# Key-projection block: four transpose banks, one shared bank for small PSUM results, a first context load in four column pieces; token-block pair loops rolled back into one loop per engine

A Trainium2 kernel in raw Bass, reviewed for correctness before it was run.

## The reference

~~~python
import numpy as np
import jax
import jax.numpy as jnp
def _softmax(x, axis=-1):
    return jax.nn.softmax(x, axis=axis)
def _gelu(x):
    return jax.nn.gelu(x, approximate=True)
def _silu(x):
    return jax.nn.silu(x)
def _sigmoid(x):
    return jax.nn.sigmoid(x)
def _layernorm(x, axis=-1, eps=1e-05):
    m = jnp.mean(x, axis=axis, keepdims=True)
    v = jnp.var(x, axis=axis, keepdims=True)
    return (x - m) / jnp.sqrt(v + eps)
def _scatter_add(tgt, idx, src, axis=0):
    return tgt.at[idx].add(src)
def _segment_sum(src, seg, n):
    return jax.ops.segment_sum(src, seg, n)
kernel_name = 'mk_flamingo_gated_d1_seqx_r2_6e1307'
def setup_inputs(seed: int=0):
    np.random.seed(seed)
    _w = jnp.asarray
    def _rec_inputs():
        import jax
        import jax.numpy as jnp
        _rk = jax.random.key(seed)
        x = -7.109e-05 + 0.9999 * jax.random.normal(jax.random.fold_in(_rk, 1), (4, 1024, 2048), jnp.float32)
        _lenS = 1024 - jax.random.randint(jax.random.fold_in(_rk, 7), (4,), 0, max(1, 1024 // 4) + 1, jnp.int32)
        _lenS2 = 64 - jax.random.randint(jax.random.fold_in(_rk, 8), (4,), 0, max(1, 64 // 4) + 1, jnp.int32)
        _ctx_4096P = jax.random.normal(jax.random.fold_in(_rk, 11), (4, 16, 2048), jnp.float32)
        _ctx_4096c = jax.random.dirichlet(jax.random.fold_in(_rk, 511), 0.3 * jnp.ones((16,), jnp.float32), (4, 64))
        _ctx_4096t = jnp.einsum('bsk,bkd->bsd', _ctx_4096c, _ctx_4096P)
        _ctx_4096t = _ctx_4096t * jax.lax.rsqrt(jnp.mean(jnp.square(_ctx_4096t)) + 1e-12) * 0.953939
        ctx_4096 = -2.6191e-05 + 0.999952 * (_ctx_4096t + 0.3 * jax.random.normal(jax.random.fold_in(_rk, 611), (4, 64, 2048), jnp.float32))
        _g = jax.random.normal(jax.random.fold_in(_rk, 9001), (2, 1), jnp.float32)
        _g = jnp.sign(_g) * jnp.maximum(jnp.abs(_g), 1.0) + (_g == 0) * 1.0
        g_xattn = _g[0]
        g_ffn = _g[1]
        return (x, ctx_4096, g_xattn, g_ffn)
    x, ctx_4096, g_xattn, g_ffn = _rec_inputs()
    def _L0_xattn_setup():
        import jax, jax.numpy as jnp
        import numpy as np
        TEXT_DIM = 2048
        FEATURE_DIM = 2048
        def _xavier_uniform(key, shape):
            fan_in, fan_out = (shape[1], shape[0])
            limit = float(np.sqrt(6.0 / (fan_in + fan_out)))
            return jax.random.uniform(key, shape, jnp.float32, -limit, limit)
        key = jax.random.key(seed)
        k1, k2, k3, k4 = jax.random.split(key, 4)
        text = jax.random.normal(k1, (8, 1024, TEXT_DIM), jnp.float32)
        features = jax.random.normal(k2, (8, 288, FEATURE_DIM), jnp.float32)
        Wq = _xavier_uniform(k3, (FEATURE_DIM, TEXT_DIM))
        bq = jnp.zeros((FEATURE_DIM,), jnp.float32)
        Wk = _xavier_uniform(k4, (FEATURE_DIM, FEATURE_DIM))
        bk = jnp.zeros((FEATURE_DIM,), jnp.float32)
        return {'text': text, 'features': features, 'Wq': Wq, 'bq': bq, 'Wk': Wk, 'bk': bk}
    _L0_xattn_all = _L0_xattn_setup()
    _L0_xattn_in = {k: v for k, v in _L0_xattn_all.items() if k in ('Wq', 'bq', 'Wk', 'bk')}
    del _L0_xattn_all
    def _L0_ffn_setup():
        import jax, jax.numpy as jnp
        import numpy as np
        HID, BOT, RDIM, NSLOT, K, VB = (2048, 64, 48, 512, 8, 128)
        TAU_LOW, TAU_HIGH, EARLY_EXIT = (0.5, 2.0, 0.05)
        def _uncertainty(h, Wu1, bu1, Wu2, bu2):
            var = jnp.var(h, axis=-1)
            log_var = jnp.log1p(var)
            norm_var = log_var / (jnp.mean(log_var) + 1e-06)
            learned = (jax.nn.gelu(h @ Wu1.T + bu1) @ Wu2.T + bu2)[..., 0]
            return jnp.clip(norm_var * 0.5 + jax.nn.sigmoid(learned) * 2.5, 0.0, 5.0)
        key = jax.random.key(seed)
        ks = jax.random.split(key, 12)
        B, S = (2, 1024)
        return {'hidden_states': jax.random.normal(ks[0], (B, S, HID), dtype=jnp.float32), 'Wq': jax.random.normal(ks[1], (BOT, HID), dtype=jnp.float32) / np.sqrt(HID), 'Wr': jax.random.normal(ks[2], (RDIM, BOT), dtype=jnp.float32) / np.sqrt(BOT), 'aux_keys': jax.random.normal(ks[3], (NSLOT, BOT), dtype=jnp.float32) * 0.01, 'aux_values': jax.random.normal(ks[4], (NSLOT, HID), dtype=jnp.float32) * 0.02, 'Wvd': jax.random.normal(ks[5], (VB, HID), dtype=jnp.float32) * 0.1 / np.sqrt(HID), 'Wvu': jax.random.normal(ks[6], (HID, VB), dtype=jnp.float32) * 0.1 / np.sqrt(VB), 'Wu1': jax.random.normal(ks[7], (HID // 4, HID), dtype=jnp.float32) / np.sqrt(HID), 'bu1': jnp.zeros((HID // 4,), dtype=jnp.float32), 'Wu2': jax.random.normal(ks[8], (1, HID // 4), dtype=jnp.float32) * 0.01, 'bu2': jnp.zeros((1,), dtype=jnp.float32), 'gate_w1': jnp.float32(0.5), 'gate_bias': jnp.float32(-1.0), 'log_rel': jnp.zeros((NSLOT,), dtype=jnp.float32)}
    _L0_ffn_all = _L0_ffn_setup()
    _L0_ffn_in = {k: v for k, v in _L0_ffn_all.items() if k in ('Wq', 'Wr', 'aux_keys', 'aux_values', 'Wvd', 'Wvu', 'Wu1', 'bu1', 'Wu2', 'bu2', 'gate_w1', 'gate_bias', 'log_rel')}
    del _L0_ffn_all
    return {'x': x, 'ctx_4096': ctx_4096, 'g_xattn': g_xattn, 'g_ffn': g_ffn, 'L0_xattn_Wq': _L0_xattn_in['Wq'], 'L0_xattn_bq': _L0_xattn_in['bq'], 'L0_xattn_Wk': _L0_xattn_in['Wk'], 'L0_xattn_bk': _L0_xattn_in['bk'], 'L0_ffn_Wq': _L0_ffn_in['Wq'], 'L0_ffn_Wr': _L0_ffn_in['Wr'], 'L0_ffn_aux_keys': _L0_ffn_in['aux_keys'], 'L0_ffn_aux_values': _L0_ffn_in['aux_values'], 'L0_ffn_Wvd': _L0_ffn_in['Wvd'], 'L0_ffn_Wvu': _L0_ffn_in['Wvu'], 'L0_ffn_Wu1': _L0_ffn_in['Wu1'], 'L0_ffn_bu1': _L0_ffn_in['bu1'], 'L0_ffn_Wu2': _L0_ffn_in['Wu2'], 'L0_ffn_bu2': _L0_ffn_in['bu2'], 'L0_ffn_gate_w1': _L0_ffn_in['gate_w1'], 'L0_ffn_gate_bias': _L0_ffn_in['gate_bias'], 'L0_ffn_log_rel': _L0_ffn_in['log_rel']}
def reference(x, ctx_4096, g_xattn, g_ffn, L0_xattn_Wq, L0_xattn_bq, L0_xattn_Wk, L0_xattn_bk, L0_ffn_Wq, L0_ffn_Wr, L0_ffn_aux_keys, L0_ffn_aux_values, L0_ffn_Wvd, L0_ffn_Wvu, L0_ffn_Wu1, L0_ffn_bu1, L0_ffn_Wu2, L0_ffn_bu2, L0_ffn_gate_w1, L0_ffn_gate_bias, L0_ffn_log_rel):
    import jax
    import jax.numpy as jnp
    def _L0_xattn_ref(text, features, Wq, bq, Wk, bk):
        import jax, jax.numpy as jnp
        import numpy as np
        TEXT_DIM = 2048
        FEATURE_DIM = 2048
        def _xavier_uniform(key, shape):
            fan_in, fan_out = (shape[1], shape[0])
            limit = float(np.sqrt(6.0 / (fan_in + fan_out)))
            return jax.random.uniform(key, shape, jnp.float32, -limit, limit)
        Q = jnp.einsum('btx,dx->btd', text, Wq) + bq
        K = jnp.einsum('bpx,dx->bpd', features, Wk) + bk
        scale = 1.0 / jnp.sqrt(jnp.asarray(K.shape[-1], K.dtype))
        scores = jnp.einsum('btd,bpd->btp', Q, K) * scale
        attn = jax.nn.softmax(scores, axis=-1)
        attended = jnp.einsum('btp,bpd->btd', attn, features)
        return attended
    def _L0_ffn_ref(hidden_states, Wq, Wr, aux_keys, aux_values, Wvd, Wvu, Wu1, bu1, Wu2, bu2, gate_w1, gate_bias, log_rel):
        import jax, jax.numpy as jnp
        import numpy as np
        HID, BOT, RDIM, NSLOT, K, VB = (2048, 64, 48, 512, 8, 128)
        TAU_LOW, TAU_HIGH, EARLY_EXIT = (0.5, 2.0, 0.05)
        def _uncertainty(h, Wu1, bu1, Wu2, bu2):
            var = jnp.var(h, axis=-1)
            log_var = jnp.log1p(var)
            norm_var = log_var / (jnp.mean(log_var) + 1e-06)
            learned = (jax.nn.gelu(h @ Wu1.T + bu1) @ Wu2.T + bu2)[..., 0]
            return jnp.clip(norm_var * 0.5 + jax.nn.sigmoid(learned) * 2.5, 0.0, 5.0)
        query = hidden_states @ Wq.T
        rq = query @ Wr.T
        rk = aux_keys @ Wr.T
        router_scores = jnp.einsum('bsr,nr->bsn', rq, rk) / np.sqrt(RDIM) + log_rel
        top_scores, top_idx = jax.lax.top_k(router_scores, K)
        sel_keys = aux_keys[top_idx]
        attn = jnp.einsum('bsd,bskd->bsk', query, sel_keys) / np.sqrt(BOT) + log_rel[top_idx]
        w = jax.nn.softmax(attn, axis=-1)
        sel_vals = aux_values[top_idx]
        aux_out = jnp.einsum('bsk,bskh->bsh', w, sel_vals)
        aux_out = aux_out @ Wvd.T @ Wvu.T
        u = _uncertainty(hidden_states, Wu1, bu1, Wu2, bu2)
        u_norm = jnp.clip((u - TAU_LOW) / (TAU_HIGH - TAU_LOW), 0.0, 1.0)
        gate = jax.nn.sigmoid(gate_w1 * u_norm + gate_bias)
        gate = jnp.where(gate < EARLY_EXIT, 0.0, gate)
        return hidden_states + gate[..., None] * aux_out
    x = x + jnp.tanh(g_xattn[0]) * _L0_xattn_ref(_layernorm(x, axis=-1), ctx_4096, L0_xattn_Wq, L0_xattn_bq, L0_xattn_Wk, L0_xattn_bk)
    x = x + jnp.tanh(g_ffn[0]) * _L0_ffn_ref(_layernorm(x, axis=-1), L0_ffn_Wq, L0_ffn_Wr, L0_ffn_aux_keys, L0_ffn_aux_values, L0_ffn_Wvd, L0_ffn_Wvu, L0_ffn_Wu1, L0_ffn_bu1, L0_ffn_Wu2, L0_ffn_bu2, L0_ffn_gate_w1, L0_ffn_gate_bias, L0_ffn_log_rel)
    return x
_drawn_inputs = setup_inputs
def setup_inputs(seed=0):
    import zlib
    import numpy as np
    out = dict(_drawn_inputs(seed))
    spreads = {'L0_xattn_bq': (0.0, 0.313),
     'L0_xattn_bk': (0.0, 0.8),
     'L0_ffn_bu1': (0.0, 0.8),
     'L0_ffn_log_rel': (0.0, 0.8)}
    factors = {'L0_ffn_Wq': 8.0,
     'L0_ffn_Wr': 8.0,
     'L0_ffn_aux_keys': 8.0,
     'L0_ffn_aux_values': 8.0,
     'L0_ffn_Wvd': 8.0,
     'L0_ffn_Wvu': 8.0,
     'L0_ffn_Wu1': 8.0,
     'L0_ffn_Wu2': 8.0}
    for name, (base, spread) in spreads.items():
        noise = np.random.default_rng([zlib.crc32(name.encode()), seed]).standard_normal(out[name].shape)
        drawn = base * np.exp(spread * noise) if base else spread * noise
        out[name] = jnp.asarray(drawn.astype(out[name].dtype))
    for name, factor in factors.items():
        out[name] = (out[name] * factor).astype(out[name].dtype)
    return out
~~~

## The kernel before

This version passed the check below.

Parts that the change does not touch are left out, as marked.

~~~python
from contextlib import ExitStack
import concourse.bass as bass
from concourse import mybir
P = 128
D = 2048
KC = D // P
BATCH, SEQ, NCTX = 4, 1024, 64
TILES = BATCH * SEQ // P
PAIRS = TILES // 2
CR = BATCH * NCTX
HU = 512
BOT, RDIM, NSLOT, VB, TOPK = 64, 48, 512, 128, 8
QN = 512
GROUPS = KC // 4
UA = 128
UB = HU - UA
QC = 2 * NCTX
BW = QC + BOT + UA
CWN = NCTX + BOT + HU
FFN_RING = 4
OUT_RING = 6
EPS = 1e-5
TAU_LOW, TAU_HIGH, EARLY_EXIT = 0.5, 2.0, 0.05
ATT_SCALE = 1.0 / float(D) ** 0.5
OUT_OF_RANGE = -1.0e30
PICKED = 1.0e30
ALU = mybir.AluOpType
ACT = mybir.ActivationFunctionType
AX = mybir.AxisListType
# ... lines 30 to 40 left out
class Memory:
    def __init__(self, nc, ctx, tag):
        self.nc, self.ctx, self.tag = nc, ctx, tag
    def sb(self, name, shape, dt=F32):
        return self.ctx.enter_context(self.nc.sbuf_tensor(f"{self.tag}_{name}", shape, dt))
    def ps(self, name, shape=(P, QN), dt=F32):
        return self.ctx.enter_context(self.nc.psum_tensor(f"{self.tag}_{name}", list(shape), dt))
    def sem(self, name):
        return self.ctx.enter_context(self.nc.semaphore(f"{self.tag}_{name}"))
def transpose_group(pe, bank, src, g, ident, rows=P):
    for k in range(4):
        c = 4 * g + k
# ... lines 53 to 55 left out
def keys_block(nc, io, scr, keep):
    with ExitStack() as ctx:
        m = Memory(nc, ctx, "ky")
        rows, T, ctxT, KT = keep["rows"], keep["T"], keep["ctxT"], keep["KT"]
        ident, ones, bias = keep["ident"], keep["ones"], keep["bias_cols"]
        crow = [m.sb(f"ctx_rows{r}", [P, D]) for r in range(2)]
        raw = m.sb("bias_rows", [2 * KC, P])
        stats = [m.sb(f"stats{r}", [P, 4, 6]) for r in range(2)]
        mv = [m.sb(f"mv{r}", [P, 2]) for r in range(2)]
        diag = [m.sb(f"diag{r}", [P, P]) for r in range(2)]
        kf = [m.sb(f"key_f32_{u}", [P, CR]) for u in range(2)]
        dot = m.sb("bq_dot", [P, CR])
        bank = [m.ps(f"bank{i}") for i in range(2)]
        kp = [m.ps(f"keys{u}") for u in range(2)]
        ps_row, ps_mu, ps_bias = m.ps("bq_row"), m.ps("mu"), m.ps("bias")
        ctx_in = [m.sem(f"ctx_in{r}") for r in range(2)]
        small_in, ident_zero, ident_done = m.sem("small_in"), m.sem("ident_zero"), m.sem("ident_done")
        diag_done, mu_ready, bias_turned = m.sem("diag_done"), m.sem("mu_ready"), m.sem("bias_turned")
        bias_done = m.sem("bias_done")
        gates_ready, next_hi, next_lo = m.sem("gates_ready"), m.sem("next_hi"), m.sem("next_lo")
        rows_in = [m.sem(f"rows_in{u}") for u in range(2)]
        next_in = keep["wq_in"]
        turned, hi_done, lo_done = m.sem("turned"), m.sem("hi_done"), m.sem("lo_done")
        product, biased, key_hi, key_lo = m.sem("product"), m.sem("biased"), m.sem("key_hi"), m.sem("key_lo")
        dot_done, row_done = m.sem("dot_done"), m.sem("row_done")
        block = ctx.enter_context(nc.Block())
        wk = io["Wk"].rearrange("(t p) d -> t p d", p=P)
        C = 2 * GROUPS
        def load(sp, n, u):
            sp.dma_start(rows[u][:], wk[bass.ds(n, 1)].rearrange("o p d -> p (o d)")).then_inc(rows_in[u], 16)
        @block.sync
        def _(sp):
            for r in range(2):
                sp.dma_start(crow[r][:], io["ctx"][r * P:(r + 1) * P, :]).then_inc(ctx_in[r], 16)
            for u in range(2):
                load(sp, u, u)
            sp.dma_start(scr["ctx"], io["ctx"]).then_inc(keep["ctx_stored"], 16)
            sp.dma_start(raw[0:KC, :], io["bk"].rearrange("(c p) -> c p", p=P)).then_inc(small_in, 16)
            sp.dma_start(raw[KC:2 * KC, :], io["bq"].rearrange("(c p) -> c p", p=P)).then_inc(small_in, 16)
            for dst, src in (("tgx", "g_xattn"), ("tgf", "g_ffn"), ("w1", "gate_w1"), ("gb", "gate_bias"),
                             ("bu2", "bu2")):
                sp.dma_start(keep[dst][:], io[src].broadcast_to([P, 1])).then_inc(small_in, 16)
            with sp.Fori(1, KC // 2) as j:
                for u in range(2):
                    sp.wait_ge(turned, C + GROUPS * (2 * j + u - 1))
                    load(sp, 2 * j + u, u)
            for u in range(2):
                sp.wait_ge(turned, C + GROUPS * (KC + u - 1))
                load_wq(sp, io, rows, next_in, u, u)
        @block.gpsimd
        def _(pool):
            pool.memset(ident[:], 0.0).then_inc(ident_zero, 1)
            pool.memset(ones[:], 1.0).then_inc(ident_done, 1)
            pool.wait_ge(ident_zero, 1)
            pool.affine_select(out=ident[:], in_=ident[:], compare_op=ALU.not_equal, fill=1.0, base=0,
                               pattern=[[-1, P]], channel_multiplier=1).then_inc(ident_done, 1)
        @block.tensor
        def _(pe):
            pe.wait_ge(ident_done, 2)
            for n in range(C):
                if n % GROUPS == 0:
                    pe.wait_ge(ctx_in[n // GROUPS], 16)
                if n >= 2:
                    pe.wait_ge(lo_done, n - 1)
                transpose_group(pe, bank[n % 2], crow[n // GROUPS], n % GROUPS, ident).then_inc(turned, 1)
            for g in range(GROUPS):
                if g == 0:
                    pe.wait_ge(rows_in[0], 16)
                pe.wait_ge(lo_done, C + g - 1)
                transpose_group(pe, bank[g % 2], rows[0], g, ident).then_inc(turned, 1)
            pe.wait_ge(small_in, 16 * 7)
            pe.transpose(ps_bias[:, 0:2 * KC], raw[:], ident[0:2 * KC, 0:2 * KC]).then_inc(bias_turned, 1)
            def body(j, first=False, last=False):
                for u in range(2):
                    n = 2 * j + u
                    if not first:
                        pe.wait_ge(biased, n - 1)
                    for g in range(GROUPS):
                        pe.wait_ge(lo_done, C + GROUPS * n + g + 1)
                        for c in range(4 * g, 4 * g + 4):
                            ins = split_product(pe, kp[u][:, 0:CR], (T[u][0][:, c, :], T[u][1][:, c, :]),
                                                (ctxT[0][:, c, :], ctxT[1][:, c, :]), c == 0, c == KC - 1)
                        if g == GROUPS - 1:
                            ins.then_inc(product, 1)
                        if last and u == 1:
                            continue
                        if g == 0:
                            pe.wait_ge(rows_in[1 - u], 16 * (j + 1 + u))
                        pe.wait_ge(lo_done, C + GROUPS * (n + 1) + g - 1)
                        transpose_group(pe, bank[g % 2], rows[1 - u], g, ident).then_inc(turned, 1)
            body(0, first=True)
            pe.wait_ge(diag_done, 2)
            for r in range(2):
                ins = pe.matmul(ps_mu[:, r * P:(r + 1) * P], ones[:], diag[r][:], start=True, stop=True)
            ins.then_inc(mu_ready, 1)
            with pe.Fori(1, KC // 2 - 1) as j:
                body(j)
            body(KC // 2 - 1, last=True)
            pe.wait_ge(dot_done, KC)
            pe.matmul(ps_row[:, 0:CR], ones[:], dot[:], start=True, stop=True).then_inc(row_done, 1)
        def ctx_part(n, part):
            r, g = n // GROUPS, n % GROUPS
            return ctxT[part][:, 4 * g:4 * g + 4, r * P:(r + 1) * P]
        @block.scalar
        def _(act):
            def parts_hi(n, u):
                for g in range(GROUPS):
                    act.wait_ge(turned, C + GROUPS * n + g + 1)
                    act.activation(T[u][0][:, 4 * g:4 * g + 4, :],
                                   bank[g % 2][:].rearrange("p (k n) -> p k n", k=4),
                                   ACT.Copy).then_inc(hi_done, 1)
            def key_parts(n, u):
                act.wait_ge(biased, n + 1)
                act.activation(KT[0][:, bass.ds(n, 1), :].rearrange("p o n -> p (o n)"), kf[u][:],
                               ACT.Copy).then_inc(key_hi, 1)
            def body(j, last=False):
                for u in range(2):
                    if not (last and u == 1):
                        parts_hi(2 * j + u + 1, 1 - u)
                    key_parts(2 * j + u, u)
                    if last and u == 0:
                        act.wait_ge(next_in[0], 16)
                        act.activation(T[0][0][:].rearrange("p c x -> p (c x)"), rows[0][:],
                                       ACT.Copy).then_inc(next_hi, 1)
            for n in range(C):
                act.wait_ge(turned, n + 1)
                act.activation(ctx_part(n, 0), bank[n % 2][:].rearrange("p (k n) -> p k n", k=4),
                               ACT.Copy).then_inc(hi_done, 1)
            parts_hi(0, 0)
            act.wait_ge(small_in, 16 * 7)
            act.activation(keep["tgx"][:], keep["tgx"][:], ACT.Tanh).then_inc(gates_ready, 1)
            act.activation(keep["tgf"][:], keep["tgf"][:], ACT.Tanh).then_inc(gates_ready, 1)
            with act.Fori(0, KC // 2 - 1) as j:
                body(j)
            body(KC // 2 - 1, last=True)
        @block.vector
        def _(dve):
            def parts_lo(n, u):
                for g in range(GROUPS):
                    dve.wait_ge(hi_done, C + GROUPS * n + g + 1)
                    dve.tensor_tensor(T[u][1][:, 4 * g:4 * g + 4, :],
                                      bank[g % 2][:].rearrange("p (k n) -> p k n", k=4),
                                      f32(T[u][0][:, 4 * g:4 * g + 4, :]), ALU.subtract).then_inc(lo_done, 1)
            def key_parts(n, u):
                dve.wait_ge(product, n + 1)
                dve.tensor_scalar(kf[u][:], kp[u][:, 0:CR], bias[:, bass.ds(n, 1)], None,
                                  ALU.add).then_inc(biased, 1)
                dve.drain()
                dve.scalar_tensor_tensor(dot[:], kf[u][:], bias[:, bass.ds(KC + n, 1)], dot[:],
                                         ALU.mult, ALU.add).then_inc(dot_done, 1)
                dve.wait_ge(key_hi, n + 1)
                hi = f32(KT[0][:, bass.ds(n, 1), :]).rearrange("p o n -> p (o n)")
                dve.tensor_tensor(KT[1][:, bass.ds(n, 1), :].rearrange("p o n -> p (o n)"), kf[u][:], hi,
                                  ALU.subtract).then_inc(key_lo, 1)
            def body(j, last=False):
                for u in range(2):
                    if not (last and u == 1):
                        parts_lo(2 * j + u + 1, 1 - u)
                    key_parts(2 * j + u, u)
                    if last and u == 0:
                        dve.wait_ge(next_hi, 1)
                        dve.tensor_tensor(T[0][1][:].rearrange("p c x -> p (c x)"), rows[0][:],
                                          f32(T[0][0][:]).rearrange("p c x -> p (c x)"),
                                          ALU.subtract).then_inc(next_lo, 1)
            dve.memset(dot[:], 0.0)
            for n in range(C):
                dve.wait_ge(hi_done, n + 1)
                dve.tensor_tensor(ctx_part(n, 1), bank[n % 2][:].rearrange("p (k n) -> p k n", k=4),
                                  f32(ctx_part(n, 0)), ALU.subtract).then_inc(lo_done, 1)
            parts_lo(0, 0)
            dve.wait_ge(bias_turned, 1)
            dve.tensor_copy(bias[:], ps_bias[:, 0:2 * KC])
            for r in range(2):
                for k in range(4):
                    dve.bn_stats(stats[r][:, k, :], crow[r][:, k * QN:(k + 1) * QN])
                dve.drain()
                dve.bn_aggr(mv[r][:], stats[r][:])
                dve.drain()
                dve.tensor_scalar(diag[r][:], ident[:], mv[r][:, 0:1], None, ALU.mult).then_inc(diag_done, 1)
            body(0)
            dve.wait_ge(mu_ready, 1)
# ... lines 237 to 244 left out
            dve.tensor_scalar(keep["bq_rows"][:].rearrange("p b n -> p (b n)"), ps_row[:, 0:CR],
                              ATT_SCALE, None, ALU.mult)
def load_wq(sp, io, rows, sems, n, u):
    wq = io["Wq"].rearrange("(c p) (t x) -> t p c x", p=P, x=P)
    sp.dma_start(rows[u][:].rearrange("p (c x) -> p c x", x=P),
                 wq[bass.ds(n, 1)].rearrange("o p c x -> p (o c) x")).then_inc(sems[u], 16)
def score_weights_block(nc, io, scr, keep):
    with ExitStack() as ctx:
# ... lines 253 to 267 left out
        def _(sp):
# ... lines 269 to 273 left out
            def body(j, first=False):
                for u in range(2):
                    n = 2 * j + u
                    if not (first and u == 0):
                        sp.wait_ge(lo_done, 2 * (n - 2))
                    load_wq(sp, io, rows, rows_in, n, u)
                    if not (first and u == 0):
# ... lines 281 to 284 left out
            for u in range(2):
                sp.wait_ge(lo_done, 2 * (KC - 2 + u))
                load_ffn(sp, io, rows, keep["ffn_in"], u)
            for n in range(KC - 3, KC):
# ... lines 289 to 302 left out
        def _(act):
# ... lines 304 to 307 left out
            def step(n, u, j, first=False, ahead=True):
# ... lines 309 to 311 left out
                if not first:
                    act.wait_ge(stored[u], 32 * j)
                act.activation(out[u][0][:], mp[u][:, 0:CR], ACT.Copy).then_inc(out_hi, 1)
            weights_hi(1, 1)
            for u in range(2):
# ... lines 317 to 329 left out
        def _(dve):
            def weights_lo(n, u):
                for h in range(2):
                    dve.wait_ge(hi_done, 2 * (n - 1) + h + 1)
                    dve.tensor_tensor(half(T[u][1], h), half(wq_rows[u], h), f32(half(T[u][0], h)),
                                      ALU.subtract).then_inc(lo_done, 1)
            def step(n, u, ahead=True):
                if ahead:
                    weights_lo(n + 2, u)
                dve.wait_ge(out_hi, n + 1)
                dve.tensor_tensor(out[u][1][:], mp[u][:, 0:CR], f32(out[u][0][:]), ALU.subtract).then_inc(out_lo, 1)
            weights_lo(1, 1)
            for n in range(4):
# ... lines 343 to 354 left out
        def _(pe):
            def body(j, first=False):
                for u in range(2):
# ... lines 358 to 360 left out
                    for c in range(KC):
                        if c % (KC // 2) == 0 and not (first and u == 0):
                            pe.wait_ge(lo_done, 2 * (n - 1) + c // (KC // 2) + 1)
                        ins = split_product(pe, mp[u][:, 0:CR], (T[u][0][:, c, :], T[u][1][:, c, :]),
                                            (KT[0][:, c, :], KT[1][:, c, :]), c == 0, c == KC - 1)
# ... lines 366 to 369 left out
def ffn_jobs(io):
    av = io["aux_values"].rearrange("(t p) d -> t p d", p=P)
    wu1 = io["Wu1"].rearrange("(t p) d -> t p d", p=P)
    return ([(io["Wvd"], P), (None, P), (av[0], P), (av[1], P), (io["fWq"], BOT), (wu1[0], P), (av[2], P), (av[3], P)]
            + [(wu1[t], P) for t in range(1, 4)])
def load_ffn(sp, io, rows, sems, n):
    (src, r), u = ffn_jobs(io)[n], n % FFN_RING
    if src is None:
        sp.dma_start(rows[u][:].rearrange("p (c v) -> p c v", v=VB),
                     io["Wvu"].rearrange("(c p) v -> p c v", p=P)).then_inc(sems[u], 16)
    else:
        sp.dma_start(rows[u][0:r, :], src).then_inc(sems[u], 16)
def ffn_block(nc, io, scr, keep):
    with ExitStack() as ctx:
# ... lines 384 to 410 left out
        WVU = 1
        PRODUCTS = (4, 8)
# ... lines 413 to 418 left out
        def _(sp):
# ... lines 420 to 427 left out
            for n in range(FFN_RING, len(jobs)):
                sp.wait_ge(turned, GROUPS * (n - FFN_RING + 1))
                load_ffn(sp, io, rows, rows_in, n)
            for n in ("bu1", "wu2"):
                sp.dma_start(keep[n][:], io[n].rearrange("(a n) -> a n", a=1).broadcast_to([P, HU])
                             ).then_inc(late_in, 16)
            sp.wait_ge(lo_done, GROUPS * (WVU + 1))
            sp.dma_start(scr["wvu"], wvuT.rearrange("p c n -> p (c n)")).then_inc(wvu_stored, 16)
            for u in range(2):
                sp.wait_ge(turned, GROUPS * (len(jobs) - 2 + u))
                load_x(sp, io, rows, keep["x_in"], u, u)
            for u in range(2):
# ... lines 440 to 444 left out
        def _(pe):
# ... lines 446 to 452 left out
            for n, (r, _) in enumerate(jobs):
                pe.wait_ge(rows_in[n % FFN_RING], 16 * (n // FFN_RING + 1))
                for g in range(GROUPS):
                    if n:
                        pe.wait_ge(lo_done, GROUPS * (n - 1) + g + 1)
                    transpose_group(pe, bank[g], rows[n % FFN_RING], g, ident, r).then_inc(turned, 1)
                if n in PRODUCTS:
                    pe.wait_ge(lo_done, GROUPS * n)
                    for c in range(KC):
                        ins = split_product(pe, ps_av[:, 0:2 * P], (wvd[0][:, c, :], wvd[1][:, c, :]),
# ... lines 463 to 466 left out
                if n == 2:
# ... lines 468 to 470 left out
                    ins.then_inc(keys_turned, 1)
                    pe.transpose(ps_g[0:BOT, 0:RDIM], wr[:], ident[0:RDIM, 0:RDIM]).then_inc(wr_turned, 1)
                if n == 3:
                    pe.wait_ge(keys_out, 1)
# ... lines 475 to 487 left out
        def _(act):
            for n, (r, dst) in enumerate(jobs):
# ... lines 490 to 495 left out
                for g in range(GROUPS):
                    act.wait_ge(turned, GROUPS * n + g + 1)
                    act.activation(dst[0][:, 4 * g:4 * g + 4, :],
                                   bank[g][:, 0:4 * r].rearrange("p (k n) -> p k n", k=4),
# ... lines 500 to 512 left out
        def _(dve):
            dve.memset(q2s[BOT:BOT + 2, :].bitcast(F32), 1.0)
            for n, (r, dst) in enumerate(jobs):
                for g in range(GROUPS):
                    turned_group = bank[g][:, 0:4 * r].rearrange("p (k n) -> p k n", k=4)
                    if n == WVU:
                        dve.wait_ge(turned, GROUPS * n + g + 1)
                        dve.tensor_copy(wvuT[:, 4 * g:4 * g + 4, :], turned_group).then_inc(lo_done, 1)
                    else:
                        dve.wait_ge(hi_done, high_parts(n) + g + 1)
                        dve.tensor_tensor(dst[1][:, 4 * g:4 * g + 4, :], turned_group,
                                          f32(dst[0][:, 4 * g:4 * g + 4, :]), ALU.subtract).then_inc(lo_done, 1)
                if n in PRODUCTS:
                    dve.wait_ge(product, PRODUCTS.index(n) + 1)
# ... lines 527 to 532 left out
                if n == 2:
                    dve.wait_ge(keys_turned, 1)
                    dve.tensor_copy(akT[0:BOT, :], ps_small[0:BOT, :]).then_inc(keys_out, 1)
                    dve.wait_ge(wr_turned, 1)
                    dve.tensor_copy(wrT[:], ps_g[0:BOT, 0:RDIM]).then_inc(wr_out, 1)
# ... lines 538 to 540 left out
                if n == 4:
                    dve.wait_ge(g_ready, 1)
                    dve.tensor_scalar(gate2, ps_g[:], 1.0 / float(RDIM) ** 0.5, None, ALU.mult).then_inc(slot_f32, 1)
                    dve.wait_ge(keys_turned, 2)
                    dve.tensor_copy(akT8, ps_small[:]).then_inc(slot_f32, 1)
                if n == 5:
                    dve.wait_ge(slot_hi, 1)
# ... lines 548 to 553 left out
            dve.tensor_scalar(keep["wu2"][:], keep["wu2"][:], 0.5, None, ALU.mult)
def load_x(sp, io, rows, sems, t, u):
    sp.dma_start(rows[u][:], io["x"].rearrange("(t p) d -> t p d", p=P)[bass.ds(t, 1)].rearrange("o p d -> p (o d)")
                 ).then_inc(sems[u], 16)
def load_ctx(sp, scr, keep, b):
    sp.dma_start(f32(keep["ctx_out"][1][0:NCTX, b, :]),
                 scr["ctx"][b * NCTX:(b + 1) * NCTX, :]).then_inc(keep["ctx_in"][b], 16)
def context_high(act, keep, done, b):
    hi, raw = keep["ctx_out"]
    act.wait_ge(keep["ctx_in"][b], 16)
    act.activation(hi[0:NCTX, b, :], f32(raw[0:NCTX, b, :]), ACT.Copy)
    act.activation(hi[NCTX:P, b, :], f32(raw[0:NCTX, b, :]), ACT.Copy).then_inc(done, 1)
def context_low(pool, keep, high_done, done, b):
    hi, raw = keep["ctx_out"]
    pool.wait_ge(high_done, b + 1)
    pool.tensor_tensor(raw[0:NCTX, b, :], f32(raw[0:NCTX, b, :]), f32(hi[0:NCTX, b, :]), ALU.subtract).then_inc(done, 1)
def load_batch_b(sp, scr, keep, b):
    for part in range(2):
        for k, name in enumerate(("mt", "cent")):
            sp.dma_start(f32(keep["bw"][part][:, :, k * NCTX:(k + 1) * NCTX]),
                         scr[name][part, :, :, bass.ds(b * NCTX, NCTX)]).then_inc(keep["b_in"], 16)
def middle_pairs(engine, body):
    body(1)
    with engine.Fori(1, PAIRS // 2 - 1) as q:
        for h in range(2):
            body(2 * q + h)
    body(PAIRS - 2)
def token_block(nc, io, scr, keep):
    with ExitStack() as ctx:
        m = Memory(nc, ctx, "tk")
        ident = keep["ident"]
        bw, wu, rs1, rs2, av = keep["bw"], keep["wu"], keep["rs1"], keep["rs2"], keep["av"]
        x = keep["rows"]
        xT = [tuple(z[:, i * D:(i + 1) * D].rearrange("p (c n) -> p c n", n=P) for i in range(2)) for z in keep["Z"]]
        cw1, cw2 = m.sb("cw_stack", [P, CWN], F32R), m.sb("cw_low", [NCTX, CWN], F32R)
        stats = m.sb("stats", [P, 4, 6])
        mv = [m.sb(f"mean_var{u}", [P, 2]) for u in range(2)]
        nmean = [m.sb(f"nmean{u}", [P, 1]) for u in range(2)]
        rstd1 = [m.sb(f"rstd1_{u}", [P, 1]) for u in range(2)]
# ... lines 593 to 619 left out
        S = {n: m.sem(n) for n in (
# ... lines 621 to 627 left out
        G = GROUPS
# ... lines 629 to 634 left out
        def _(sp):
# ... lines 636 to 642 left out
            for t in range(2, 8):
                sp.wait_ge(S["turned"], G * (t - 1))
                load_x(sp, io, x, x_in, t, t % 2)
            sp.wait_ge(S["cw_stored"], 64)
            with sp.Fori(1, BATCH) as b:
                for k in range(8):
                    sp.wait_ge(S["turned"], G * (8 * b + k - 1))
                    load_x(sp, io, x, x_in, 8 * b + k, k % 2)
                    if k == 1:
# ... lines 652 to 655 left out
            for u in range(2):
                sp.wait_ge(S["turned"], G * (TILES + u - 1))
                load_x(sp, io, x, keep["out_x_in"], u, u)
            sp.wait_ge(S["c_sum"], TILES)
# ... lines 660 to 665 left out
        def _(pe):
            def turn_x(t, u, g, first=False):
                if not (first and g < 2):
                    pe.wait_ge(S["x_lo"], G * t + g - 1)
                transpose_group(pe, bank[g % 2], x[u], g, ident).then_inc(S["turned"], 1)
            def b_part(t, u, g):
                pe.wait_ge(S["x_lo"], G * t + g + 1)
# ... lines 673 to 682 left out
            def late_query(t, first=False):
                pe.wait_ge(S["query"], t + 1)
                if not first:
                    pe.wait_ge(S["z_out"], t)
                pe.transpose(q_turned_ps, q2[:], ident[:]).then_inc(S["q_turned"], 1)
            def late_route(t, first):
                pe.wait_ge(S["q_lo"], t + 1)
# ... lines 690 to 702 left out
            def late_z(t, more=True):
                pe.wait_ge(S["w_out"], t + 1)
                pe.wait_ge(S["att_lo"], t + 2 if more else t + 1)
                for k in range(4):
                    ins = pe.matmul(z_ps, wT[:, k * P:(k + 1) * P], av[:, k, :], start=(k == 0), stop=(k == 3))
                ins.then_inc(S["z_sum"], 1)
            def tile(t, u, late=True, late_first=False, first=False, last=False, second=False, j=None):
                pe.wait_ge(b_in, 64 * b_of(j))
                if not (first or second):
# ... lines 712 to 728 left out
                if first:
                    pe.wait_ge(S["cw_scaled"], 2)
                pe.transpose(att_turned_ps, att2[u][:], ident[:]).then_inc(S["att_turned"], 1)
                a_part(t, u, 2, first)
                if not last:
# ... lines 734 to 757 left out
                    ins = split_product(pe, wide_ps[r][:, 0:UB], left, (wu[0][:, c, :], wu[1][:, c, :]), c == 0,
                                        c == KC - 1)
                ins.then_inc(S["cw_product"], 1)
            context_products(0)
            pe.wait_ge(S["centred"], 1)
            turn_x(0, 0, 0, first=True)
            turn_x(0, 0, 1, first=True)
            context_products(1)
            turn_x(0, 0, 2, first=True)
            turn_x(0, 0, 3, first=True)
            tile(0, 0, late=False, first=True, j=0)
            tile(1, 1, late_first=True, second=True, j=0)
            middle_pairs(pe, lambda j: [tile(2 * j + u, u, j=j) for u in range(2)])
            tile(TILES - 2, 0, j=PAIRS - 1)
            tile(TILES - 1, 1, j=PAIRS - 1, last=True)
            late_query(TILES - 1)
            late_route(TILES - 1, False)
            late_turn_w(TILES - 1)
            late_z(TILES - 1, more=False)
        @block.scalar
        def _(act):
            def centre(t, u, j):
                act.wait_ge(S["mean_var"], t + 1)
                act.activation(x[u][:], x[u][:], ACT.Identity, bias=nmean[u][:, 0:1]).then_inc(S["centred"], 1)
            def x_hi(t, u, g):
                act.wait_ge(S["turned"], G * t + g + 1)
                act.activation(xT[u][0][:, 4 * g:4 * g + 4, :], bank[g % 2][:].rearrange("p (k n) -> p k n", k=4),
                               ACT.Copy).then_inc(S["x_hi"], 1)
# ... lines 786 to 801 left out
            def late_exp(t):
                act.wait_ge(S["slots"], t + 1)
                act.activation(ws[:], ws[:], ACT.Exp, bias=wneg[:, 0:1], accum_out=wsum[:]).then_inc(S["slot_exp"], 1)
            def late_w_out(t, first):
                act.wait_ge(S["w_turned"], t + 1)
# ... lines 807 to 809 left out
            def late_tanh(t):
                act.wait_ge(S["inner"], t + 1)
                act.activation(act1[:], act1[:], ACT.Tanh, scale=0.7978845608028654).then_inc(S["tanh"], 1)
            def tile(t, u, late=True, late_first=False, last=False, ahead=True, j=None):
                if late:
                    late_square(t - 1)
# ... lines 816 to 834 left out
            def context_hi(r):
                act.wait_ge(S["cw_scaled"], r + 1)
                act.activation(cw_hi[r][:], cw[r], ACT.Copy).then_inc(S["cw_high"], 1)
            for t in range(2):
                centre(t, t, 0)
            context_hi(0)
            act.wait_ge(S["cw_product"], 2)
            for g in range(G):
                x_hi(0, 0, g)
            context_hi(1)
            tile(0, 0, late=False, j=0)
            tile(1, 1, late_first=True, j=0)
            middle_pairs(act, lambda j: [tile(2 * j + u, u, j=j) for u in range(2)])
            tile(TILES - 2, 0, ahead=False)
            tile(TILES - 1, 1, last=True, ahead=False)
            t = TILES - 1
            late_square(t)
            late_q_hi(t, False)
            late_tanh(t)
            context_high(act, keep, keep["ctx_hi"], 0)
            late_exp(t)
            act.wait_ge(keep["wvu_in"], 16)
            act.activation(keep["wvu_out"][0], f32(keep["wvu_out"][1]), ACT.Copy).then_inc(keep["wvu_hi"], 1)
            late_w_out(t, False)
        @block.gpsimd
        def _(pool):
# ... lines 861 to 883 left out
                pool.tensor_copy(keep["att"][:, bass.ds(t, 1), :].rearrange("p o n -> p (o n)"),
                                 att2[u][:, 0:NCTX]).then_inc(S["kept_att"], 1)
            pool.memset(keep["minus_half"][:], -0.5)
            pool.memset(keep["eps"][:], EPS).then_inc(S["kept_stats"], 1)
            pool.drain()
            for t in range(2):
                first_rstd(t, t)
            keep_att(0, 0)
            first_rstd(2, 0)
            late(0, 0)
            keep_att(1, 1)
            first_rstd(3, 1)
            def pair(j):
                for u in range(2):
                    t = 2 * j + u
                    late(t - 1, 1 - u)
                    keep_att(t, u)
                    first_rstd(t + 2, u)
            middle_pairs(pool, pair)
            for t in (TILES - 2, TILES - 1):
                late(t - 1, 1 - t % 2)
                keep_att(t, t % 2)
            late(TILES - 1, 1)
            context_low(pool, keep, keep["ctx_hi"], keep["ctx_lo"], 0)
        @block.vector
        def _(dve):
            def moments_of(t, u, j, quarters):
                dve.wait_ge(x_in[u], 16 * j + 16)
                for k in quarters:
                    dve.bn_stats(stats[:, k, :], x[u][:, k * QN:(k + 1) * QN])
            def moments(t, u):
                dve.drain()
# ... lines 916 to 989 left out
            def late_z(t):
# ... lines 991 to 994 left out
                dve.tensor_scalar(keep["z"][:, bass.ds(t, 1), :].rearrange("p o n -> p (o n)"), z_ps,
                                  winv[:, 0:1], None, ALU.mult).then_inc(S["z_out"], 1)
            def tile(t, u, j, late=True, last=False, ahead=True, first=False, second=False):
                if late:
                    late_stats(t - 1, 1 - u, (j if u else j - 1) // 4, second)
# ... lines 1000 to 1036 left out
            dve.tensor_scalar(keep["cov_scale"][:], keep["tgx"][:], 2.0 / D, None, ALU.mult)
            for t in range(2):
                moments_of(t, t, 0, range(4))
                moments(t, t)
            context_scale(0)
            context_lo(0)
            for g in range(G):
                x_lo(0, 0, g)
            context_scale(1)
            context_lo(1)
            tile(0, 0, 0, late=False, first=True)
            tile(1, 1, 0, second=True)
            middle_pairs(dve, lambda j: [tile(2 * j + u, u, j) for u in range(2)])
            tile(TILES - 2, 0, PAIRS - 1, ahead=False)
            tile(TILES - 1, 1, PAIRS - 1, ahead=False, last=True)
            t, u = TILES - 1, 1
            late_stats(t, u, BATCH - 1, False)
            late_scale(t, u)
            late_q_lo(t)
            late_poly(t)
            late_slots(t)
            late_learned(t, u)
            late_z(t)
def output_block(nc, io, keep):
    with ExitStack() as ctx:
# ... lines 1062 to 1064 left out
        RING = OUT_RING
# ... lines 1066 to 1078 left out
        S = {n: m.sem(n) for n in ("scaled", "turned", "hi", "lo", "affine", "summed", "added", "half_bias", "ready", "logged",
# ... lines 1080 to 1082 left out
        FULL, REST = TILES // RING, TILES % RING
# ... lines 1084 to 1102 left out
        def _(pe):
            def turn(t, u):
                pe.wait_ge(S["scaled"], t + 1)
                pe.transpose(turn_ps[u][:, 0:P], az[u][:, 0:P], ident[:])
                pe.transpose(turn_ps[u][:, P:2 * P], az[u][:, P:2 * P], ident[:]).then_inc(S["turned"], 1)
            def chunk(t, u, n, b, first):
                if not first:
# ... lines 1110 to 1136 left out
        def _(act):
            def hi(t, u):
                act.wait_ge(S["turned"], t + 1)
                act.activation(azT[u][:], turn_ps[u][:, 0:2 * P], ACT.Copy).then_inc(S["hi"], 1)
            def affine(t, s, j):
# ... lines 1142 to 1158 left out
            act.wait_ge(S["half_bias"], 1)
            act.activation(v["th"][:], learned, ACT.Tanh, bias=half_bu2[:, 0:1], scale=0.5).then_inc(S["unit"], 1)
            context_high(act, keep, keep["ctx_hi"], 1)
            act.wait_ge(S["squashed"], 1)
# ... lines 1163 to 1250 left out
def gated_cross_attention_and_memory(nc, io):
    scr = {
        "mt": nc.dram_tensor("scratch_mt", [2, P, KC, CR], F32).ap(),
        "cent": nc.dram_tensor("scratch_centred", [2, P, KC, CR], F32).ap(),
        "cw": nc.dram_tensor("scratch_cw", [2, CR, CWN], F32).ap(),
        "ctx": nc.dram_tensor("scratch_ctx", [CR, D], F32).ap(),
        "wvu": nc.dram_tensor("scratch_wvu", [P, D], F32).ap(),
    }
    with ExitStack() as outer:
# ... lines 1260 to 1284 left out
        with ExitStack() as second:
            m = Memory(nc, second, "b")
            W = keep["weights"] = [m.sb(f"weights{i}", [P, KC * (BW + UB)], F32R) for i in range(2)]
# ... lines 1288 to 1301 left out
_INS = {"x": "x", "ctx_4096": "ctx", "g_xattn": "g_xattn", "g_ffn": "g_ffn", "L0_xattn_Wq": "Wq",
# ... lines 1303 to 1307 left out
_SHAPES = {"x": (BATCH * SEQ, D), "ctx": (CR, D), "g_xattn": (1, 1), "g_ffn": (1, 1), "bu2": (1, 1),
           "gate_w1": (1, 1), "gate_bias": (1, 1), "wu2": (HU,)}
def kernel(**inputs):
# ... lines 1311 to 1316 left out
    for name, short in _INS.items():
# ... lines 1318 to 1321 left out
        io[short] = nc.dram_tensor(f"in_{short}_dram", a.shape, _mybir.dt.from_np(a.dtype), kind="ExternalInput").ap()
    io["out"] = nc.dram_tensor("out_0_dram", (BATCH * SEQ, D), F32, kind="ExternalOutput").ap()
# ... lines 1324 to 1327 left out
~~~

## The change

The key block should start sooner and stall less. The first 128 context rows arrive as four column quarters, so TensorE can turn the first group as soon as its quarter is in, and four transpose banks let it run further ahead of the hi/lo split. The PSUM for the extra banks comes from packing the bias, mean and bias-dot results into one bank. In the token block, the peeled and doubled pair loop is replaced by a single loop over the middle pairs on each engine.

~~~diff
--- before.py
+++ after.py
@@ -64,11 +64,12 @@
         mv = [m.sb(f"mv{r}", [P, 2]) for r in range(2)]
         diag = [m.sb(f"diag{r}", [P, P]) for r in range(2)]
         kf = [m.sb(f"key_f32_{u}", [P, CR]) for u in range(2)]
         dot = m.sb("bq_dot", [P, CR])
-        bank = [m.ps(f"bank{i}") for i in range(2)]
+        bank = [m.ps(f"bank{i}") for i in range(GROUPS)]
         kp = [m.ps(f"keys{u}") for u in range(2)]
-        ps_row, ps_mu, ps_bias = m.ps("bq_row"), m.ps("mu"), m.ps("bias")
+        ps_small = m.ps("small")
+        ps_row, ps_mu, ps_bias = ps_small[:, 0:CR], ps_small[:, CR:2 * CR], ps_small[:, 0:2 * KC]
         ctx_in = [m.sem(f"ctx_in{r}") for r in range(2)]
         small_in, ident_zero, ident_done = m.sem("small_in"), m.sem("ident_zero"), m.sem("ident_done")
         diag_done, mu_ready, bias_turned = m.sem("diag_done"), m.sem("mu_ready"), m.sem("bias_turned")
         bias_done = m.sem("bias_done")
@@ -84,10 +85,12 @@
         def load(sp, n, u):
             sp.dma_start(rows[u][:], wk[bass.ds(n, 1)].rearrange("o p d -> p (o d)")).then_inc(rows_in[u], 16)
         @block.sync
         def _(sp):
-            for r in range(2):
-                sp.dma_start(crow[r][:], io["ctx"][r * P:(r + 1) * P, :]).then_inc(ctx_in[r], 16)
+            for g in range(GROUPS):
+                sp.dma_start(crow[0][:, g * QN:(g + 1) * QN],
+                             io["ctx"][0:P, g * QN:(g + 1) * QN]).then_inc(ctx_in[0], 16)
+            sp.dma_start(crow[1][:], io["ctx"][P:2 * P, :]).then_inc(ctx_in[1], 16)
             for u in range(2):
                 load(sp, u, u)
             sp.dma_start(scr["ctx"], io["ctx"]).then_inc(keep["ctx_stored"], 16)
             sp.dma_start(raw[0:KC, :], io["bk"].rearrange("(c p) -> c p", p=P)).then_inc(small_in, 16)
@@ -112,18 +115,17 @@
         @block.tensor
         def _(pe):
             pe.wait_ge(ident_done, 2)
             for n in range(C):
-                if n % GROUPS == 0:
-                    pe.wait_ge(ctx_in[n // GROUPS], 16)
-                if n >= 2:
-                    pe.wait_ge(lo_done, n - 1)
-                transpose_group(pe, bank[n % 2], crow[n // GROUPS], n % GROUPS, ident).then_inc(turned, 1)
+                pe.wait_ge(ctx_in[n // GROUPS], 16 * (n % GROUPS + 1) if n < GROUPS else 16)
+                if n >= GROUPS:
+                    pe.wait_ge(lo_done, n - GROUPS + 1)
+                transpose_group(pe, bank[n % GROUPS], crow[n // GROUPS], n % GROUPS, ident).then_inc(turned, 1)
             for g in range(GROUPS):
                 if g == 0:
                     pe.wait_ge(rows_in[0], 16)
-                pe.wait_ge(lo_done, C + g - 1)
-                transpose_group(pe, bank[g % 2], rows[0], g, ident).then_inc(turned, 1)
+                pe.wait_ge(lo_done, C + g - GROUPS + 1)
+                transpose_group(pe, bank[g], rows[0], g, ident).then_inc(turned, 1)
             pe.wait_ge(small_in, 16 * 7)
             pe.transpose(ps_bias[:, 0:2 * KC], raw[:], ident[0:2 * KC, 0:2 * KC]).then_inc(bias_turned, 1)
             def body(j, first=False, last=False):
                 for u in range(2):
@@ -140,10 +142,9 @@
                         if last and u == 1:
                             continue
                         if g == 0:
                             pe.wait_ge(rows_in[1 - u], 16 * (j + 1 + u))
-                        pe.wait_ge(lo_done, C + GROUPS * (n + 1) + g - 1)
-                        transpose_group(pe, bank[g % 2], rows[1 - u], g, ident).then_inc(turned, 1)
+                        transpose_group(pe, bank[g], rows[1 - u], g, ident).then_inc(turned, 1)
             body(0, first=True)
             pe.wait_ge(diag_done, 2)
             for r in range(2):
                 ins = pe.matmul(ps_mu[:, r * P:(r + 1) * P], ones[:], diag[r][:], start=True, stop=True)
@@ -161,9 +162,9 @@
             def parts_hi(n, u):
                 for g in range(GROUPS):
                     act.wait_ge(turned, C + GROUPS * n + g + 1)
                     act.activation(T[u][0][:, 4 * g:4 * g + 4, :],
-                                   bank[g % 2][:].rearrange("p (k n) -> p k n", k=4),
+                                   bank[g][:].rearrange("p (k n) -> p k n", k=4),
                                    ACT.Copy).then_inc(hi_done, 1)
             def key_parts(n, u):
                 act.wait_ge(biased, n + 1)
                 act.activation(KT[0][:, bass.ds(n, 1), :].rearrange("p o n -> p (o n)"), kf[u][:],
@@ -178,9 +179,9 @@
                         act.activation(T[0][0][:].rearrange("p c x -> p (c x)"), rows[0][:],
                                        ACT.Copy).then_inc(next_hi, 1)
             for n in range(C):
                 act.wait_ge(turned, n + 1)
-                act.activation(ctx_part(n, 0), bank[n % 2][:].rearrange("p (k n) -> p k n", k=4),
+                act.activation(ctx_part(n, 0), bank[n % GROUPS][:].rearrange("p (k n) -> p k n", k=4),
                                ACT.Copy).then_inc(hi_done, 1)
             parts_hi(0, 0)
             act.wait_ge(small_in, 16 * 7)
             act.activation(keep["tgx"][:], keep["tgx"][:], ACT.Tanh).then_inc(gates_ready, 1)
@@ -193,9 +194,9 @@
             def parts_lo(n, u):
                 for g in range(GROUPS):
                     dve.wait_ge(hi_done, C + GROUPS * n + g + 1)
                     dve.tensor_tensor(T[u][1][:, 4 * g:4 * g + 4, :],
-                                      bank[g % 2][:].rearrange("p (k n) -> p k n", k=4),
+                                      bank[g][:].rearrange("p (k n) -> p k n", k=4),
                                       f32(T[u][0][:, 4 * g:4 * g + 4, :]), ALU.subtract).then_inc(lo_done, 1)
             def key_parts(n, u):
                 dve.wait_ge(product, n + 1)
                 dve.tensor_scalar(kf[u][:], kp[u][:, 0:CR], bias[:, bass.ds(n, 1)], None,
@@ -219,9 +220,9 @@
                                           ALU.subtract).then_inc(next_lo, 1)
             dve.memset(dot[:], 0.0)
             for n in range(C):
                 dve.wait_ge(hi_done, n + 1)
-                dve.tensor_tensor(ctx_part(n, 1), bank[n % 2][:].rearrange("p (k n) -> p k n", k=4),
+                dve.tensor_tensor(ctx_part(n, 1), bank[n % GROUPS][:].rearrange("p (k n) -> p k n", k=4),
                                   f32(ctx_part(n, 0)), ALU.subtract).then_inc(lo_done, 1)
             parts_lo(0, 0)
             dve.wait_ge(bias_turned, 1)
             dve.tensor_copy(bias[:], ps_bias[:, 0:2 * KC])
@@ -571,14 +572,8 @@
     for part in range(2):
         for k, name in enumerate(("mt", "cent")):
             sp.dma_start(f32(keep["bw"][part][:, :, k * NCTX:(k + 1) * NCTX]),
                          scr[name][part, :, :, bass.ds(b * NCTX, NCTX)]).then_inc(keep["b_in"], 16)
-def middle_pairs(engine, body):
-    body(1)
-    with engine.Fori(1, PAIRS // 2 - 1) as q:
-        for h in range(2):
-            body(2 * q + h)
-    body(PAIRS - 2)
 def token_block(nc, io, scr, keep):
     with ExitStack() as ctx:
         m = Memory(nc, ctx, "tk")
         ident = keep["ident"]
@@ -766,9 +761,11 @@
             turn_x(0, 0, 2, first=True)
             turn_x(0, 0, 3, first=True)
             tile(0, 0, late=False, first=True, j=0)
             tile(1, 1, late_first=True, second=True, j=0)
-            middle_pairs(pe, lambda j: [tile(2 * j + u, u, j=j) for u in range(2)])
+            with pe.Fori(1, PAIRS - 1) as j:
+                for u in range(2):
+                    tile(2 * j + u, u, j=j)
             tile(TILES - 2, 0, j=PAIRS - 1)
             tile(TILES - 1, 1, j=PAIRS - 1, last=True)
             late_query(TILES - 1)
             late_route(TILES - 1, False)
@@ -843,9 +840,11 @@
                 x_hi(0, 0, g)
             context_hi(1)
             tile(0, 0, late=False, j=0)
             tile(1, 1, late_first=True, j=0)
-            middle_pairs(act, lambda j: [tile(2 * j + u, u, j=j) for u in range(2)])
+            with act.Fori(1, PAIRS - 1) as j:
+                for u in range(2):
+                    tile(2 * j + u, u, j=j)
             tile(TILES - 2, 0, ahead=False)
             tile(TILES - 1, 1, last=True, ahead=False)
             t = TILES - 1
             late_square(t)
@@ -892,15 +891,14 @@
             first_rstd(2, 0)
             late(0, 0)
             keep_att(1, 1)
             first_rstd(3, 1)
-            def pair(j):
+            with pool.Fori(1, PAIRS - 1) as j:
                 for u in range(2):
                     t = 2 * j + u
                     late(t - 1, 1 - u)
                     keep_att(t, u)
                     first_rstd(t + 2, u)
-            middle_pairs(pool, pair)
             for t in (TILES - 2, TILES - 1):
                 late(t - 1, 1 - t % 2)
                 keep_att(t, t % 2)
             late(TILES - 1, 1)
@@ -1045,9 +1043,11 @@
             context_scale(1)
             context_lo(1)
             tile(0, 0, 0, late=False, first=True)
             tile(1, 1, 0, second=True)
-            middle_pairs(dve, lambda j: [tile(2 * j + u, u, j) for u in range(2)])
+            with dve.Fori(1, PAIRS - 1) as j:
+                for u in range(2):
+                    tile(2 * j + u, u, j)
             tile(TILES - 2, 0, PAIRS - 1, ahead=False)
             tile(TILES - 1, 1, PAIRS - 1, ahead=False, last=True)
             t, u = TILES - 1, 1
             late_stats(t, u, BATCH - 1, False)
~~~

## The check

The check is the build for the chip, then a run in the instruction-level simulator with its race detector on. The run must end, and the outputs must be finite and agree with the reference within bounds. The ways it can end:

A. it passes
B. a data race: two accesses to the same memory (SBUF, PSUM or DRAM) that nothing orders, a PSUM bank conflict among them
C. a semaphore race: a wait that different increments can meet, or an increment or clear that is not ordered with a wait and can change what the wait sees
D. deadlock or hang: instructions wait on each other for ever, whether the build finds the cycle, the simulator stops, or the run times out
E. NaN or inf turns up in an output or on the way
F. wrong values: finite, but they differ from the reference by more than the check allows
G. a read of memory that was never written or still holds another tile's data, or an access out of bounds
H. the build refuses the kernel: no space, an operand or instruction that the hardware rules do not allow, or a check of the builder such as low-precision accumulation
I. the chip stops the program with an error

## The review, before the run

**Bank count.** Before, the key block held 2 + 2 + 3 = 7 PSUM tensors. Now it holds 4 `bank`, 2 `kp` and 1 `ps_small`, again 7 of 8 banks. Safe.

**Transpose ring, context part.** Group n writes `bank[n % GROUPS]`, last used by n-4. `pe.wait_ge(lo_done, n - GROUPS + 1)` asks for n-3 increments, so groups 0 to n-4 are split. The low part waits on `hi_done`, so both readers have finished. Safe.

**Transpose ring, first key rows.** The index is 8+g and 8 % 4 = 0, so `bank[g]` is right. The previous user is 4+g, and `C + g - GROUPS + 1` = 5+g is exact. Safe.

**Removed wait in `body`.** Group g of row tile n+1 overwrites `bank[g]`, last filled by index 8+4n+g. The wait at the head of the same g iteration, `lo_done, C + GROUPS * n + g + 1`, already covers it. ACT and VectorE both read `bank[g]` too. `T`, `rows` and `kp` keep their old ordering. Increments per trip are unchanged, and no new cycle of waits appears.

**`ps_small`.**
- `ps_bias` uses columns 0:32, `ps_mu` 256:512 and `ps_row` 0:256.
- The `ps_mu` write waits for `diag_done` 2, which VectorE raises after its copy of `ps_bias`, with drains between.
- The `ps_row` write waits for `dot_done` KC. Its last increments follow `mu_ready` and the lines after it in VectorE's order. Some of those lines are hidden, but a mean read placed there precedes the later dots.
- Each `start=True` clears written-bits over the whole bank, but no accumulation is open across them and data stays. Two starts already shared the old `ps_mu` bank.

**Token loops.** PAIRS is 16. The old form ran 1, then 2..13, then 14; `Fori(1, PAIRS - 1)` runs 1..14 on all four engines. `t = 2 * j + u` and `j // 4` get the same values. Safe on the visible code.

**Context load: the least trusted place.** SP issues four DMAs back to back:
`io["ctx"][0:P, g * QN:(g + 1) * QN]).then_inc(ctx_in[0], 16)`
Nothing waits between them and all four count on one semaphore. TensorE then waits in steps:
`pe.wait_ge(ctx_in[n // GROUPS], 16 * (n % GROUPS + 1) if n < GROUPS else 16)`
so the thresholds are 16, 32, 48 and 64.

Only 64 is unambiguous. A value of 16 says that 16 increments came from somewhere among four transfers in flight. Quarter 1 finishing first would meet it, as would a mix of per-engine increments from several quarters. The transpose of `crow[0][:, 0:512]` would then read columns that have not landed.

Issuing all four from SP does not repair this. The Trainium skill's DMA page says completion is not first-in-first-out per issuing engine, and that two in-flight DMAs sharing a semaphore can satisfy an intermediate wait before the earlier one has landed; it asks for one semaphore per in-flight slot.

The visible old code keeps that rule. `small_in` is waited on only at its total, 16*7. `rows_in` has one semaphore per slot, and a slot's reload waits on `turned`. `ctx_in` held one DMA per semaphore. The new partial waits are the only ones in view that break it. A race detector should object at the first wait of 16, before any value matters. If it treats one queue as ordered, nothing else visible fails.

**Other reads of `crow[0]`.** `bn_stats` follows `bias_turned`, after TensorE has passed 64 and `ctx_in[1]`. Safe.

**Shapes and numerics.** The quarters tile 2048 columns as 4*512 and match the four chunks of each transpose group. Arithmetic is unchanged.

Chances: A 17%, B 8%, C 69%, D 1%, E 1%, F 1%, G 2%, H 1%, I 0%.

Forecast: C

## The result

The version failed with a semaphore race.

~~~text
SemaphoreRace: PE (I-116) waits for semaphore $128 ky_ctx_in0 >= 16, which can be met by SP (I-52) (incremented it to 16) and also by SP (I-55) (incremented it to 64): on hardware the wait may pass after either.
~~~

## The repair

A later version passed the same check. Against the failing version:

~~~diff
--- before.py
+++ after.py
@@ -63,39 +63,39 @@
         stats = [m.sb(f"stats{r}", [P, 4, 6]) for r in range(2)]
         mv = [m.sb(f"mv{r}", [P, 2]) for r in range(2)]
         diag = [m.sb(f"diag{r}", [P, P]) for r in range(2)]
         kf = [m.sb(f"key_f32_{u}", [P, CR]) for u in range(2)]
         dot = m.sb("bq_dot", [P, CR])
         bank = [m.ps(f"bank{i}") for i in range(GROUPS)]
         kp = [m.ps(f"keys{u}") for u in range(2)]
         ps_small = m.ps("small")
         ps_row, ps_mu, ps_bias = ps_small[:, 0:CR], ps_small[:, CR:2 * CR], ps_small[:, 0:2 * KC]
-        ctx_in = [m.sem(f"ctx_in{r}") for r in range(2)]
+        quarter_in, rest_in = [m.sem(f"quarter_in{g}") for g in range(GROUPS)], m.sem("rest_in")
         small_in, ident_zero, ident_done = m.sem("small_in"), m.sem("ident_zero"), m.sem("ident_done")
         diag_done, mu_ready, bias_turned = m.sem("diag_done"), m.sem("mu_ready"), m.sem("bias_turned")
         bias_done = m.sem("bias_done")
         gates_ready, next_hi, next_lo = m.sem("gates_ready"), m.sem("next_hi"), m.sem("next_lo")
         rows_in = [m.sem(f"rows_in{u}") for u in range(2)]
         next_in = keep["wq_in"]
         turned, hi_done, lo_done = m.sem("turned"), m.sem("hi_done"), m.sem("lo_done")
         product, biased, key_hi, key_lo = m.sem("product"), m.sem("biased"), m.sem("key_hi"), m.sem("key_lo")
         dot_done, row_done = m.sem("dot_done"), m.sem("row_done")
         block = ctx.enter_context(nc.Block())
         wk = io["Wk"].rearrange("(t p) d -> t p d", p=P)
         C = 2 * GROUPS
         def load(sp, n, u):
             sp.dma_start(rows[u][:], wk[bass.ds(n, 1)].rearrange("o p d -> p (o d)")).then_inc(rows_in[u], 16)
         @block.sync
         def _(sp):
             for g in range(GROUPS):
                 sp.dma_start(crow[0][:, g * QN:(g + 1) * QN],
-                             io["ctx"][0:P, g * QN:(g + 1) * QN]).then_inc(ctx_in[0], 16)
-            sp.dma_start(crow[1][:], io["ctx"][P:2 * P, :]).then_inc(ctx_in[1], 16)
+                             io["ctx"][0:P, g * QN:(g + 1) * QN]).then_inc(quarter_in[g], 16)
+            sp.dma_start(crow[1][:], io["ctx"][P:2 * P, :]).then_inc(rest_in, 16)
             for u in range(2):
                 load(sp, u, u)
             sp.dma_start(scr["ctx"], io["ctx"]).then_inc(keep["ctx_stored"], 16)
             sp.dma_start(raw[0:KC, :], io["bk"].rearrange("(c p) -> c p", p=P)).then_inc(small_in, 16)
             sp.dma_start(raw[KC:2 * KC, :], io["bq"].rearrange("(c p) -> c p", p=P)).then_inc(small_in, 16)
             for dst, src in (("tgx", "g_xattn"), ("tgf", "g_ffn"), ("w1", "gate_w1"), ("gb", "gate_bias"),
                              ("bu2", "bu2")):
                 sp.dma_start(keep[dst][:], io[src].broadcast_to([P, 1])).then_inc(small_in, 16)
             with sp.Fori(1, KC // 2) as j:
@@ -110,19 +110,19 @@
             pool.memset(ident[:], 0.0).then_inc(ident_zero, 1)
             pool.memset(ones[:], 1.0).then_inc(ident_done, 1)
             pool.wait_ge(ident_zero, 1)
             pool.affine_select(out=ident[:], in_=ident[:], compare_op=ALU.not_equal, fill=1.0, base=0,
                                pattern=[[-1, P]], channel_multiplier=1).then_inc(ident_done, 1)
         @block.tensor
         def _(pe):
             pe.wait_ge(ident_done, 2)
             for n in range(C):
-                pe.wait_ge(ctx_in[n // GROUPS], 16 * (n % GROUPS + 1) if n < GROUPS else 16)
+                pe.wait_ge(quarter_in[n] if n < GROUPS else rest_in, 16)
                 if n >= GROUPS:
                     pe.wait_ge(lo_done, n - GROUPS + 1)
                 transpose_group(pe, bank[n % GROUPS], crow[n // GROUPS], n % GROUPS, ident).then_inc(turned, 1)
             for g in range(GROUPS):
                 if g == 0:
                     pe.wait_ge(rows_in[0], 16)
                 pe.wait_ge(lo_done, C + g - GROUPS + 1)
                 transpose_group(pe, bank[g], rows[0], g, ident).then_inc(turned, 1)
             pe.wait_ge(small_in, 16 * 7)
~~~

## Why

**The fault.** The change splits the load of `crow[0]` into four DMAs and counts all four on one semaphore:

`io["ctx"][0:P, g * QN:(g + 1) * QN]).then_inc(ctx_in[0], 16)`

The loop around it has no wait, so SP issues all four back to back. TensorE then waits in steps:

`pe.wait_ge(ctx_in[n // GROUPS], 16 * (n % GROUPS + 1) if n < GROUPS else 16)`

For n = 0, 1, 2, 3 the thresholds are 16, 32, 48 and 64. The first three take the semaphore's value to name a particular quarter, but the value only counts increments. While four transfers are in flight, 16 increments may come from any of them.

**How the message comes about.** The tool names the wait for `ky_ctx_in0 >= 16`, which is the n = 0 wait. In the simulated order I-52 brought the semaphore to 16 and I-55 brought it to 64. At 16 per DMA, 64 is the fourth total, and 52 to 55 are four consecutive numbers, which fits the loop over g = 0 to 3.

No wait in the kernel orders the first quarter's completion before the fourth quarter's increments. The increment that meets the wait could therefore belong to either, and the tool says that "on hardware the wait may pass after either". The waits for 32 and 48 have the same form; the printed message covers only the first. The wait for 64 needs all four DMAs and is sound.

The version before had one DMA on each `ctx_in` semaphore, so a wait for 16 could mean only one thing.

**The repair.** Two changes remove the fault and need each other:

- `io["ctx"][0:P, g * QN:(g + 1) * QN]).then_inc(quarter_in[g], 16)` gives each quarter its own semaphore.
- `pe.wait_ge(quarter_in[n] if n < GROUPS else rest_in, 16)` makes transpose group n wait for the full count of the quarter it reads.

Each semaphore now has one producer, and 16 is its complete count. Group n reads columns `n * QN` to `(n + 1) * QN`, which are exactly what quarter n writes. This cures the fault: the transpose is now ordered after its own data. It also keeps the early start that the split was for.

The move from `ctx_in[1]` to `rest_in` is only a new name; that semaphore already had a single DMA. VectorE's later `bn_stats` on `crow[0]` stays covered, because it follows `bias_turned`, which TensorE raises after passing all four quarter waits.

**What had nothing to do with it.** The four-bank transpose ring, the wait removed from `body`, the shared `ps_small` bank and the rolled-back token loops are untouched by the repair, and the later version passed with them.

A single wait for 64 before the first transpose would also remove the ambiguity, at the cost of the early start (not run).

**Not settled.** No run above shows stale data or wrong output values. The printed result is the race report alone, so whether the simulator's own order would have given right numbers is unknown.

## On a chip

Yes, harm is possible: the Trainium skill's DMA page says that two in-flight DMAs sharing a semaphore can satisfy a wait before the earlier one has fully landed, and reports stale partitions seen that way on trn2. Here a first transpose could turn part of `crow[0]` before it arrives and feed wrong context into the keys, with no error raised. No chip run of this kernel is shown.

## The review in hindsight

The forecast was right, and so was the cause. The deciding step was to list the thresholds 16, 32, 48 and 64 against four DMAs issued with no wait between them, and to see that "Only 64 is unambiguous." Comparing with `small_in`, waited on only at its total, and `rows_in`, reloaded only after a wait, showed why these neighbours were sound and this one was not. The predicted point of failure, the first wait of 16, is the one in the message.

One detail is loose. The review offers "Quarter 1 finishing first" beside a mix of per-engine increments. By the skill page, an engine's increment lands only after that engine's earlier writes, and all four quarters have the same partition shape and should use the same 16 engines. The mix is thus the firmer scenario on hardware: a fast engine posts for two quarters while a slow one has posted for none. The verdict does not depend on this, since the tool accepts either DMA as the one that meets the wait.

The checks of the bank ring, `ps_small` and the loop ranges hold up: the later version passes with all of them.

## What to carry to other kernels

When one load is split into several DMAs so that a consumer can start early, look at every wait below the full total on a shared semaphore. If the DMAs are in flight together, a partial count does not say which piece has landed, even when one engine issued them in order. Give each piece its own semaphore and wait for its full 16, or wait once for the total. Where a shared semaphore is waited on in steps, check that each DMA is held back until the earlier count has been waited for.
